# Software-pipelined pairwise-dot-product kernel: loop boundary moved by one further unit on PE and the two copy engines, and reuse of the pair buffer signalled by the Pool engine

A Trainium2 kernel in raw Bass, reviewed for correctness before it was run.

## The reference

~~~python
import numpy as np
import jax
import jax.numpy as jnp
def _softmax(x, axis=-1):
    return jax.nn.softmax(x, axis=axis)
def _gelu(x):
    return jax.nn.gelu(x, approximate=True)
def _silu(x):
    return jax.nn.silu(x)
def _sigmoid(x):
    return jax.nn.sigmoid(x)
def _layernorm(x, axis=-1, eps=1e-05):
    m = jnp.mean(x, axis=axis, keepdims=True)
    v = jnp.var(x, axis=axis, keepdims=True)
    return (x - m) / jnp.sqrt(v + eps)
def _scatter_add(tgt, idx, src, axis=0):
    return tgt.at[idx].add(src)
def _segment_sum(src, seg, n):
    return jax.ops.segment_sum(src, seg, n)
kernel_name = 'mk_rec_standalone_d1_rec_r8_b642ab'
def setup_inputs(seed: int=0):
    np.random.seed(seed)
    _w = jnp.asarray
    def _rec_inputs():
        import jax
        import jax.numpy as jnp
        _rk = jax.random.key(seed)
        r_embeddings = 8.78143e-05 + 1.00007 * jax.random.normal(jax.random.fold_in(_rk, 1), (2048, 27, 128), jnp.float32)
        return r_embeddings
    r_embeddings = _rec_inputs()
    def _L0_rec_setup():
        import jax, jax.numpy as jnp
        import numpy as np
        NUM_FEATURES = 27
        FEATURE_DIM = 128
        BATCH = 2048
        _TRIU_I, _TRIU_J = np.triu_indices(NUM_FEATURES, k=1)
        key = jax.random.key(seed)
        embeddings = jax.random.normal(key, (BATCH, NUM_FEATURES, FEATURE_DIM), dtype=jnp.float32)
        return {'embeddings': embeddings}
    _L0_rec_all = _L0_rec_setup()
    _L0_rec_in = {k: v for k, v in _L0_rec_all.items() if k in ()}
    del _L0_rec_all
    return {'r_embeddings': r_embeddings}
def reference(r_embeddings):
    import jax
    import jax.numpy as jnp
    def _L0_rec_ref(embeddings):
        import jax, jax.numpy as jnp
        import numpy as np
        NUM_FEATURES = 27
        FEATURE_DIM = 128
        BATCH = 2048
        _TRIU_I, _TRIU_J = np.triu_indices(NUM_FEATURES, k=1)
        B = embeddings.shape[0]
        interactions = jnp.einsum('bfd,bgd->bfg', embeddings, embeddings)
        flat_interactions = interactions[:, _TRIU_I, _TRIU_J]
        flat_embeddings = embeddings.reshape(B, -1)
        return jnp.concatenate([flat_embeddings, flat_interactions], axis=1)
    y = _L0_rec_ref(r_embeddings)
    return y
_drawn_inputs = setup_inputs
def setup_inputs(seed=0):
    import zlib
    import numpy as np
    out = dict(_drawn_inputs(seed))
    spreads = {}
    factors = {}
    for name, (base, spread) in spreads.items():
        noise = np.random.default_rng([zlib.crc32(name.encode()), seed]).standard_normal(out[name].shape)
        drawn = base * np.exp(spread * noise) if base else spread * noise
        out[name] = jnp.asarray(drawn.astype(out[name].dtype))
    for name, factor in factors.items():
        out[name] = (out[name] * factor).astype(out[name].dtype)
    return out
~~~

## The kernel before

This version passed the check below.

~~~python
from contextlib import ExitStack
import concourse.bass as bass
from concourse import mybir
F32 = mybir.dt.float32
ALU = mybir.AluOpType
P = 128
QUAD = 32
GROUP = P // QUAD
TILES_PER_SUPER = 4
BANK = 512
def build(nc, x, out):
    batches, feats, dim = x.shape
    assert dim == P and feats <= QUAD and batches % (P * TILES_PER_SUPER) == 0
    flat = feats * dim
    n_pairs = feats * (feats - 1) // 2
    firsts = feats - 1
    supers = batches // (P * TILES_PER_SUPER)
    assert supers >= 2
    groups = P // GROUP
    units = 4
    gram_unit = groups // units
    assert gram_unit * P == 2 * BANK
    tr_cut = [(feats * u + units - 1) // units for u in range(units + 1)]
    turn_cut = [(firsts * u + units - 1) // units for u in range(units + 1)]
    pair_at = [f * firsts - f * (f - 1) // 2 for f in range(feats)]
    fills = TILES_PER_SUPER * units + units
    with ExitStack() as ctx:
        def sb(name, shape):
            return ctx.enter_context(nc.sbuf_tensor(name, shape, F32))
        def sem(name):
            return ctx.enter_context(nc.semaphore(name))
        ident = sb("ident", [P, P])
        tile_x = [sb(f"tile_x{s}", [P, feats, dim]) for s in range(TILES_PER_SUPER)]
        xT = [sb(f"xT{s}", [P, P, QUAD]) for s in range(2)]
        gram = sb("gram", [P, TILES_PER_SUPER * groups, firsts])
        pairs = sb("pairs", [P, GROUP, n_pairs])
        tr_ps = [ctx.enter_context(nc.psum_tensor(f"tr_ps{s}", [P, 2, BANK // P, P], F32)) for s in range(2)]
        gram_ps = [ctx.enter_context(nc.psum_tensor(f"gram_ps{s}", [P, gram_unit, P], F32)) for s in range(2)]
        ident_zero = sem("ident_zero")
        consts_ready = sem("consts_ready")
        first_chunk = [sem(f"first_chunk{u}") for u in range(units)]
        x_loaded = [sem(f"x_loaded{s}") for s in range(TILES_PER_SUPER)]
        x_stored = [sem(f"x_stored{s}") for s in range(TILES_PER_SUPER)]
        tr_filled = sem("tr_filled")
        tr_copied = [sem(f"tr_copied{s}") for s in range(2)]
        gram_filled = sem("gram_filled")
        gram_copied = [sem(f"gram_copied{s}") for s in range(2)]
        pairs_stored = sem("pairs_stored")
        def rows(ap, tile):
            return ap[bass.ds(tile * P, P)]
        def halves(u):
            f0, f1 = tr_cut[u], tr_cut[u + 1]
            mid = f0 + (f1 - f0) // 2
            return (f0, mid), (mid, f1)
        def tr_fill(i, pos):
            return pos % 2, fills // 2 * i + pos // 2
        def turn_pos(final):
            return TILES_PER_SUPER * units if final else fills + 1
        block = ctx.enter_context(nc.Block())
        @block.sync
        def _(sp):
            def load(tile, slot):
                sp.dma_start(tile_x[slot][:], rows(x, tile)).then_inc(x_loaded[slot], 16)
            def store(tile, slot):
                dst = rows(out, tile)[:, 0:flat].rearrange("p (f d) -> p f d", f=feats)
                sp.dma_start(dst, tile_x[slot][:]).then_inc(x_stored[slot], 16)
            for u in range(units):
                f0, f1 = tr_cut[u], tr_cut[u + 1]
                sp.dma_start(tile_x[0][:, f0:f1, :], x[0:P, f0:f1, :]).then_inc(first_chunk[u], 16)
            for s in range(1, TILES_PER_SUPER):
                load(s, s)
            for u in range(units):
                sp.wait_ge(first_chunk[u], 16)
            store(0, 0)
            with sp.Fori(0, supers - 1) as i:
                for m in range(1, TILES_PER_SUPER + 1):
                    slot, before = m % TILES_PER_SUPER, m - 1
                    sp.wait_ge(x_loaded[slot], 16 * i + 16)
                    store(4 * i + m, slot)
                    sp.wait_ge(tr_filled, fills * i + 4 * before + 4)
                    sp.wait_ge(x_stored[before], 16 * i + 16)
                    load(4 * i + m + 3, before)
            for m in range(1, TILES_PER_SUPER):
                sp.wait_ge(x_loaded[m], 16 * supers)
                store(4 * (supers - 1) + m, m)
            for s in range(TILES_PER_SUPER):
                sp.wait_ge(x_stored[s], 16 * supers)
        @block.gpsimd
        def _(pool):
            nc.gpsimd.memset(ident[:], 0.0).then_inc(ident_zero, 1)
            pool.wait_ge(ident_zero, 1)
            nc.gpsimd.affine_select(out=ident[:], in_=ident[:], compare_op=ALU.not_equal, fill=1.0, base=0,
                                    pattern=[[-1, P]], channel_multiplier=1).then_inc(consts_ready, 1)
            for s in range(2):
                nc.gpsimd.memset(xT[s][:, :, feats:QUAD], 0.0).then_inc(consts_ready, 1)
            def store_pairs(i, final):
                for u in (units - 2, units - 1):
                    slot, uses = tr_fill(i, turn_pos(final) + u)
                    pool.wait_ge(tr_copied[slot], 2 * (uses + 1))
                dst = out[bass.ds(i * (P * TILES_PER_SUPER), P * TILES_PER_SUPER)]
                dst = dst.rearrange("(t b) n -> t b n", b=GROUP)[:, :, flat:flat + n_pairs]
                pool.dma_start(dst, pairs[:]).then_inc(pairs_stored, 16)
            with pool.Fori(0, supers - 1) as i:
                store_pairs(i, False)
            store_pairs(supers - 1, True)
            pool.wait_ge(pairs_stored, 16 * supers)
        @block.tensor
        def _(pe):
            def transpose_unit(i, m, u):
                slot, uses = tr_fill(i, 4 * m + u)
                s = m % TILES_PER_SUPER
                pe.wait_ge(tr_copied[slot], 2 * uses)
                for half, (f0, f1) in enumerate(halves(u)):
                    for f in range(f0, f1):
                        last = nc.tensor.transpose(tr_ps[slot][:, half, f - f0, :], tile_x[s][:, f, :], ident[:])
                last.then_inc(tr_filled, 1)
            def gram_products(i, m, u):
                slot = u % 2
                pe.wait_ge(gram_copied[slot], 2 * (2 * (4 * i + m) + u // 2))
                src = xT[m % 2]
                for q in range(gram_unit):
                    b0 = (u * gram_unit + q) * GROUP
                    four = src[:, b0:b0 + GROUP, :]
                    last = nc.tensor.matmul(gram_ps[slot][:, q, 0:GROUP * firsts],
                                            four.rearrange("p b f -> p (b f)"), four[:, :, 0:firsts],
                                            start=True, stop=True)
                last.then_inc(gram_filled, 1)
            def wait_xT(i, m):
                for u in (units - 2, units - 1):
                    slot, uses = tr_fill(i, 4 * m + u)
                    pe.wait_ge(tr_copied[slot], 2 * (uses + 1))
            def turn_unit(i, u, final):
                slot, uses = tr_fill(i, turn_pos(final) + u)
                pe.wait_ge(tr_copied[slot], 2 * uses)
                for f in range(turn_cut[u], turn_cut[u + 1]):
                    n = f - turn_cut[u]
                    last = nc.tensor.transpose(tr_ps[slot][:, n // 4, n % 4, :], gram[:, :, f], ident[:])
                last.then_inc(tr_filled, 1)
            def supertile(i, final):
                for m in range(TILES_PER_SUPER):
                    for u in range(units):
                        if (m, u) != (0, 0):
                            if u == 0:
                                wait_xT(i, m)
                            gram_products(i, m, u)
                        ahead, v = m + 1 + (u + 1) // units, (u + 1) % units
                        if final and ahead >= TILES_PER_SUPER:
                            continue
                        if v == 0:
                            s = ahead % TILES_PER_SUPER
                            arrived = 16 * (ahead // TILES_PER_SUPER) + (0 if s == 0 else 16)
                            pe.wait_ge(x_loaded[s], 16 * i + arrived)
                        transpose_unit(i, ahead, v)
                if not final:
                    wait_xT(i, TILES_PER_SUPER)
                    gram_products(i, TILES_PER_SUPER, 0)
                for slot in range(2):
                    pe.wait_ge(gram_copied[slot], 2 * (2 * TILES_PER_SUPER * (i + 1)))
                for u in range(units):
                    turn_unit(i, u, final)
            pe.wait_ge(consts_ready, 3)
            for u in range(units):
                pe.wait_ge(first_chunk[u], 16)
                transpose_unit(0, 0, u)
            pe.wait_ge(x_loaded[1], 16)
            transpose_unit(0, 1, 0)
            wait_xT(0, 0)
            gram_products(0, 0, 0)
            with pe.Fori(0, supers - 1) as i:
                supertile(i, False)
            supertile(supers - 1, True)
        def copy_program(eng, copy, me):
            quads = (2 * me, 2 * me + 1)
            def copy_transposes(i, m, u):
                slot, _ = tr_fill(i, 4 * m + u)
                if u == 0 and not (isinstance(i, int) and 4 * i + m < 2):
                    eng.wait_ge(gram_filled, 16 * i + 4 * m - 4)
                eng.wait_ge(tr_filled, fills * i + 4 * m + u + 1)
                f0, f1 = halves(u)[me]
                copy(xT[m % 2][:, :, f0:f1],
                     tr_ps[slot][:, me, 0:f1 - f0, :].rearrange("p f b -> p b f")).then_inc(tr_copied[slot], 1)
            def copy_blocks(i, m, u):
                slot = u % 2
                eng.wait_ge(gram_filled, 16 * i + 4 * m + u + 1)
                t0 = (m % TILES_PER_SUPER) * groups + u * gram_unit
                for b in quads:
                    part = slice(b * QUAD, (b + 1) * QUAD)
                    last = copy(gram[part, t0:t0 + gram_unit, :],
                                gram_ps[slot][part, :, b * firsts:(b + 1) * firsts])
                last.then_inc(gram_copied[slot], 1)
            def copy_turns(i, u, final):
                slot, _ = tr_fill(i, turn_pos(final) + u)
                if u == 0:
                    eng.wait_ge(pairs_stored, 16 * i)
                eng.wait_ge(tr_filled, fills * i + turn_pos(final) + u + 1)
                mine = [f for f in range(turn_cut[u], turn_cut[u + 1]) if (f - turn_cut[u]) // 4 == me]
                for f in mine:
                    n = f - turn_cut[u]
                    src = tr_ps[slot][:, n // 4, n % 4, :].rearrange("p (b g) -> p b g", b=GROUP)
                    last = copy(pairs[:, :, pair_at[f]:pair_at[f] + firsts - f], src[:, :, f + 1:feats])
                last.then_inc(tr_copied[slot], 1)
            return copy_transposes, copy_blocks, copy_turns
        def run_copies(eng, copy, me):
            copy_transposes, copy_blocks, copy_turns = copy_program(eng, copy, me)
            def supertile(i, final):
                for m in range(TILES_PER_SUPER):
                    for u in range(units):
                        if (m, u) != (0, 0):
                            copy_blocks(i, m, u)
                        ahead, v = m + 1 + (u + 1) // units, (u + 1) % units
                        if final and ahead >= TILES_PER_SUPER:
                            continue
                        copy_transposes(i, ahead, v)
                for u in range(units):
                    copy_turns(i, u, final)
                if not final:
                    copy_blocks(i, TILES_PER_SUPER, 0)
            for u in range(units):
                copy_transposes(0, 0, u)
            copy_transposes(0, 1, 0)
            copy_blocks(0, 0, 0)
            with eng.Fori(0, supers - 1) as i:
                supertile(i, False)
            supertile(supers - 1, True)
        @block.vector
        def _(dve):
            run_copies(dve, nc.vector.tensor_copy, 0)
        @block.scalar
        def _(act):
            run_copies(act, nc.scalar.copy, 1)
def kernel(r_embeddings):
    import numpy as np
    import concourse.bacc as bacc
    from concourse.bass_utils import run_bass_kernel_spmd
    x = np.ascontiguousarray(r_embeddings)
    batches, feats, dim = x.shape
    width = feats * dim + feats * (feats - 1) // 2
    nc = bacc.Bacc("TRN2", target_bir_lowering=False, num_devices=1)
    x_dram = nc.dram_tensor("in_x_dram", x.shape, mybir.dt.from_np(x.dtype), kind="ExternalInput").ap()
    out_dram = nc.dram_tensor("out_dram", (batches, width), F32, kind="ExternalOutput").ap()
    build(nc, x_dram, out_dram)
    result = run_bass_kernel_spmd(nc, [{"in_x_dram": x}], core_ids=[0])
    return result.results[0]["out_dram"]
~~~

## The change

The change moves the seam of the supertile loop one unit further on. The transpose of unit (1,1) and the gram products of unit (0,1) now run in the prologue and at the tail of each non-final supertile, so PE, VectorE and ScalarE enter a trip with two gram units already done. Reuse of `pairs` is now signalled by `pairs_free`. The Pool engine raises it once at the start and again each time a store of the pairs in its loop has completed, and the copy engines wait on it instead of on the DMA's own semaphore.

~~~diff
--- before.py
+++ after.py
@@ -45,8 +45,9 @@
         tr_copied = [sem(f"tr_copied{s}") for s in range(2)]
         gram_filled = sem("gram_filled")
         gram_copied = [sem(f"gram_copied{s}") for s in range(2)]
         pairs_stored = sem("pairs_stored")
+        pairs_free = sem("pairs_free")
         def rows(ap, tile):
             return ap[bass.ds(tile * P, P)]
         def halves(u):
             f0, f1 = tr_cut[u], tr_cut[u + 1]
@@ -99,10 +100,13 @@
                     pool.wait_ge(tr_copied[slot], 2 * (uses + 1))
                 dst = out[bass.ds(i * (P * TILES_PER_SUPER), P * TILES_PER_SUPER)]
                 dst = dst.rearrange("(t b) n -> t b n", b=GROUP)[:, :, flat:flat + n_pairs]
                 pool.dma_start(dst, pairs[:]).then_inc(pairs_stored, 16)
+            pool.sem_inc(pairs_free, 1)
             with pool.Fori(0, supers - 1) as i:
                 store_pairs(i, False)
+                pool.wait_ge(pairs_stored, 16 * i + 16)
+                pool.sem_inc(pairs_free, 1)
             store_pairs(supers - 1, True)
             pool.wait_ge(pairs_stored, 16 * supers)
         @block.tensor
         def _(pe):
@@ -138,12 +142,14 @@
                 last.then_inc(tr_filled, 1)
             def supertile(i, final):
                 for m in range(TILES_PER_SUPER):
                     for u in range(units):
-                        if (m, u) != (0, 0):
+                        if (m, u) >= (0, 2):
                             if u == 0:
                                 wait_xT(i, m)
                             gram_products(i, m, u)
+                        if (m, u) < (0, 1):
+                            continue
                         ahead, v = m + 1 + (u + 1) // units, (u + 1) % units
                         if final and ahead >= TILES_PER_SUPER:
                             continue
                         if v == 0:
@@ -157,16 +163,21 @@
                 for slot in range(2):
                     pe.wait_ge(gram_copied[slot], 2 * (2 * TILES_PER_SUPER * (i + 1)))
                 for u in range(units):
                     turn_unit(i, u, final)
+                if not final:
+                    transpose_unit(i + 1, 1, 1)
+                    gram_products(i, TILES_PER_SUPER, 1)
             pe.wait_ge(consts_ready, 3)
             for u in range(units):
                 pe.wait_ge(first_chunk[u], 16)
                 transpose_unit(0, 0, u)
             pe.wait_ge(x_loaded[1], 16)
             transpose_unit(0, 1, 0)
             wait_xT(0, 0)
             gram_products(0, 0, 0)
+            transpose_unit(0, 1, 1)
+            gram_products(0, 0, 1)
             with pe.Fori(0, supers - 1) as i:
                 supertile(i, False)
             supertile(supers - 1, True)
         def copy_program(eng, copy, me):
@@ -190,9 +201,9 @@
                 last.then_inc(gram_copied[slot], 1)
             def copy_turns(i, u, final):
                 slot, _ = tr_fill(i, turn_pos(final) + u)
                 if u == 0:
-                    eng.wait_ge(pairs_stored, 16 * i)
+                    eng.wait_ge(pairs_free, i + 1)
                 eng.wait_ge(tr_filled, fills * i + turn_pos(final) + u + 1)
                 mine = [f for f in range(turn_cut[u], turn_cut[u + 1]) if (f - turn_cut[u]) // 4 == me]
                 for f in mine:
                     n = f - turn_cut[u]
@@ -204,22 +215,28 @@
             copy_transposes, copy_blocks, copy_turns = copy_program(eng, copy, me)
             def supertile(i, final):
                 for m in range(TILES_PER_SUPER):
                     for u in range(units):
-                        if (m, u) != (0, 0):
+                        if (m, u) >= (0, 2):
                             copy_blocks(i, m, u)
+                        if (m, u) < (0, 1):
+                            continue
                         ahead, v = m + 1 + (u + 1) // units, (u + 1) % units
                         if final and ahead >= TILES_PER_SUPER:
                             continue
                         copy_transposes(i, ahead, v)
                 for u in range(units):
                     copy_turns(i, u, final)
                 if not final:
                     copy_blocks(i, TILES_PER_SUPER, 0)
+                    copy_transposes(i + 1, 1, 1)
+                    copy_blocks(i, TILES_PER_SUPER, 1)
             for u in range(units):
                 copy_transposes(0, 0, u)
             copy_transposes(0, 1, 0)
             copy_blocks(0, 0, 0)
+            copy_transposes(0, 1, 1)
+            copy_blocks(0, 0, 1)
             with eng.Fori(0, supers - 1) as i:
                 supertile(i, False)
             supertile(supers - 1, True)
         @block.vector
~~~

## The check

The check is the build for the chip, then a run in the instruction-level simulator with its race detector on. The run must end, and the outputs must be finite and agree with the reference within bounds. The ways it can end:

A. it passes
B. a data race: two accesses to the same memory (SBUF, PSUM or DRAM) that nothing orders, a PSUM bank conflict among them
C. a semaphore race: a wait that different increments can meet, or an increment or clear that is not ordered with a wait and can change what the wait sees
D. deadlock or hang: instructions wait on each other for ever, whether the build finds the cycle, the simulator stops, or the run times out
E. NaN or inf turns up in an output or on the way
F. wrong values: finite, but they differ from the reference by more than the check allows
G. a read of memory that was never written or still holds another tile's data, or an access out of bounds
H. the build refuses the kernel: no space, an operand or instruction that the hardware rules do not allow, or a check of the builder such as low-precision accumulation
I. the chip stops the program with an error

## The review, before the run

The input is [2048, 27, 128], so `supers` = 4, `units` = 4 and `fills` = 20. Each Fori runs for i = 0, 1, 2, and `supertile(3, True)` follows.

**Order of transposes on PE.** `tr_fill` numbers fills as 20i + pos, and the order of issue must match.
- The prologue issues 0–4, then G0, then `transpose_unit(0, 1, 1)` = 5, then G1.
- In a trip, (0,0) hits `continue`, (0,1) issues only fill 6, (0,2) issues G2 and fill 7, and so on to fill 20.
- The turns take 21–24. The tail `transpose_unit(i + 1, 1, 1)` is 20(i+1)+5 = 20i+25, followed by G(16i+17).
- The next trip starts at 20i+26. The final trip runs fills 6–15 and turns 16–19 in its own numbering.

No fill is repeated or dropped, and the dynamic stream equals the old one.

**Copy engines.** Their stream rotates in the same way: turns, `copy_blocks(i, 4, 0)`, `copy_transposes(i + 1, 1, 1)`, `copy_blocks(i, 4, 1)`.
- The tail transpose copy waits `tr_filled` >= 20(i+1)+6, which is exactly fill 20i+25.
- The tail block copy waits `gram_filled` >= 16i+18, which is G(16i+17). Its `t0` is 0·32+8, the same as for unit (0,1).
- `isinstance(i, int)` is reached only for u == 0, so the symbolic `i + 1` does not matter there.

**PSUM reuse.**
- Fill 5 waits `tr_copied[1]` >= 4, met by the copies of fills 1 and 3.
- Tail fill 20i+25 has uses = 10i+12, so it waits 20i+24 on slot 1. That is met after turn 20i+23 is copied.
- `gram_products(i, 4, 1)` waits `gram_copied[1]` >= 16(i+1), the same value as for (i+1, 0, 1).
- The four two-bank tensors fill the eight banks. VectorE and ScalarE read different banks of `tr_ps` and different quadrants of `gram_ps`.

**`gram` overwritten while the turns read it.** Block (4,0) is copied after `copy_turns`, which has waited for the last turn's `tr_filled`. Block (4,1) comes later on the same engine and also needs a gram issued on PE after the turns. This is safe.

**`xT`.** The tail writes xT[1]. `copy_transposes(i, 5, 0)`, earlier on the same engine, waited `gram_filled` >= 16i+16, so tile 3's products are done. Tail G17 reads xT[0], which `wait_xT(i, 4)` covers.

**`tile_x`.** Fill 20i+25 reads slot 1 after the `x_loaded[1]` wait made for fill 20i+20. SP reloads that slot only at `tr_filled` >= 20(i+1)+8, beyond this fill.

**`pairs` and `pairs_free`.** This place deserves the least trust, since the protocol is new.
- `pool.sem_inc(pairs_free, 1)` gives 1. Trip i adds one after `pool.wait_ge(pairs_stored, 16 * i + 16)`, giving i+2.
- The copiers wait `i + 1`, that is 1, 2, 3, 4. The Pool supplies 1 + 3 = 4, so the final supertile is served.
- The chain is DMA read, `pairs_stored`, Pool wait, increment, copier wait, write.
- The trap the Trainium skill describes on its PSUM page is a sequencer increment that follows an engine instruction still in flight. It does not apply: the increment follows a wait on the DMA's completion.
- Only the Pool increments it. The step to i+2 follows the `tr_copied` waits for both engines' last turns, hence both engines' earlier waits, so no increment runs ahead of a wait.
- Only one pairs DMA is in flight at a time, so 16(i+1) names one transfer.

**Deadlock.** The Pool waits for turn copies, which wait for an earlier store, so there is no cycle. In the prologue, CT5 needs T5, T5 needs CT3, and CB1 needs G1. All are issued in that order.

**Build.** `i + 1` feeds the same kind of affine expression that was already in use. One semaphore is added. `sem_inc` as a standalone engine instruction is the only new builder call, and a small risk remains there.

**Values and initialisation.** Layouts, pads, slices and fp32 arithmetic are untouched. `gram` is fully written before the turns read it.

Chances: A 0.88, B 0.03, C 0.03, D 0.02, E 0.005, F 0.01, G 0.005, H 0.015, I 0.005.

Forecast: A

## The result

The version passed the check.

## An earlier try

An earlier version of this change failed with a data race:

~~~text
PsumBankConflict: PSUM bank conflict (core 0): DVE READ(tr_ps1) and the earlier PE WRITE(tr_ps1) both use PSUM bank 2, partitions 0-31, and nothing orders them: the earlier instruction is PE instruction #307 and engine DVE is only synchronized with PE instructions through #298. Two engines may not access one 2048-byte PSUM bank within the same 32-partition quadrant at the same time, reads included and whether or not their bytes overlap (here partitions 0-127 on PE and 0-127 on DVE): the bank is one single-ported RAM per partition and the hardware does not arbitrate. On trn2 the NEFF runs to completion and NRT reports TRAINIUM_NC_ERROR_TYPE_PSUM_COLLISION (NRT_EXEC_COMPLETED_WITH_ERR, code 1004), a colliding read can return corrupted data and a colliding Activation or DVE write is mostly dropped; measured for every pairing of a PE write, an Activation read or write and a DVE read or write in one block, clean across quadrants and across banks. Order the two with a semaphore wait, or put them on different banks. (neuron-cc's scheduler fences such pairs, in a pass concourse does not run; Tile serializes the accesses to each PSUM bank.)
[cut]
~~~

From that version to this one:

~~~diff
--- before.py
+++ after.py
@@ -165,7 +165,7 @@
                 for u in range(units):
                     turn_unit(i, u, final)
                 if not final:
-                    transpose_unit(i, TILES_PER_SUPER + 1, 1)
+                    transpose_unit(i + 1, 1, 1)
                     gram_products(i, TILES_PER_SUPER, 1)
             pe.wait_ge(consts_ready, 3)
             for u in range(units):
@@ -228,7 +228,7 @@
                     copy_turns(i, u, final)
                 if not final:
                     copy_blocks(i, TILES_PER_SUPER, 0)
-                    copy_transposes(i, TILES_PER_SUPER + 1, 1)
+                    copy_transposes(i + 1, 1, 1)
                     copy_blocks(i, TILES_PER_SUPER, 1)
             for u in range(units):
                 copy_transposes(0, 0, u)
~~~

## Which parts matter

Each of these was run through the same check:

- the change without its part at lines 103 to 142 (from `with pool.Fori(0, supers - 1) as i:`) of the kernel before: failed with a data race ("PsumBankConflict: PSUM bank conflict (core 0): DVE READ(gram_ps1) and the earlier PE WRITE(gram_ps1) both use PSUM bank 6, partitions 0-31, and nothing orders them: the earlier instruction is PE instruction #61 and engine DVE is only synchronized with PE instructions through #57. Two engines may not access one 2048-byte PSUM bank within the same 32-partition quadrant at the same time, reads included and whether or not their bytes overlap (here partitions 0-127 on PE and 0-31 on DVE): the bank is one single-ported RAM per partition and the hardware does n")
- the change without its part at lines 194 to 210 (from `eng.wait_ge(pairs_stored, 16 * i)`) of the kernel before: failed with a data race ("RaceCondition: Single-core race (core 0) / WRITE(xT1) without proper synchronization with prior op WRITE(xT1) which is Activation instruction #8, but this WRITE is only synchronized with Activation instructions through #4. / Prior Instruction I-1293 : ACT TensorCopy wait:S[tr_filled]>=6 out=[dt.float32@xT1_set+10:[[4096, 128], [32, 128], [1, 4]]] in=[dt.float32@tr_ps1_set+512:[[1024, 128], [1, 128], [128, 4]]]  update:S[tr_copied1]++1")

## Why

Measured against the old kernel, the PE and copy streams do not change in order. Before, one trip ended with gram unit (4,0) and the turns, and the next trip opened with transpose (1,1) and gram (0,1). Now those two units stand at the tail of the trip, and once in the prologue. What can break is the numbering of the moved units, a unit done twice at the seam, and the new `pairs_free` handshake.

**Numbering of the tail transpose.** This is where the earlier try failed. In a non-final trip `turn_pos` returns `fills + 1` = 21, so the turns take positions 21 to 24. `transpose_unit(i, TILES_PER_SUPER + 1, 1)` also computes position 21, which belongs to turn unit 0. It gives use 10i+10 of slot 1, so PE waits for 20i+20. `transpose_unit(i + 1, 1, 1)` gives use 10(i+1)+2 and waits for 20i+24, which needs the copies of fill 20i+23.

The message agrees with a count of PE instructions, waits left out. The prologue holds 27+7+8+7+8 = 57. Trip 0 adds 101 transposes (fills 6 to 20) and 120 matmuls, reaching #278. The turns take 7, 6, 7 and 6, and turn unit 2 ends at #298. The tail transposes are #305 to #311, and #307 is the last one in the first half of `tr_ps1`, bank 2. A VectorE that is synchronized through #298 is copying turn unit 2. Nothing therefore kept PE from overwriting fill 23 before VectorE had read it.

The copy side of that try carried the same slip. It waited `tr_filled` >= 20i+22 where fill 20i+25 needs 20i+26, and the last turn had already guaranteed 20i+25. No run isolated that half.

**No unit done twice on PE.** `if (m, u) >= (0, 2):` keeps a trip from repeating gram (0,1). In the run without lines 103 to 142, the old guard repeats it in trip 0 as #58 to #65. Its wait on `gram_copied[1]` is for 0, so nothing holds it. Matmuls #58 to #61 fill the first bank of `gram_ps1`. The message names #61 and bank 6, with VectorE synchronized through #57, the last prologue matmul.

**No unit done twice on the copy engines.** In the run without lines 194 to 210, the prior write is ACT instruction #8. Counting four copies of tile 0, one for (1,0), two block copies, then (1,1), #8 is the prologue's `copy_transposes(0, 1, 1)`; its `wait:S[tr_filled]>=6` agrees. The second write to `xT1` is the repeat at (0,0) of trip 0. Its wait for `tr_filled` >= 6 is already met, and the engine is synchronized only through the copies of tile 0.

**`pairs` reuse.** The Pool engine waits `pool.wait_ge(pairs_stored, 16 * i + 16)` and then increments, so the count reaches i+2 only after store i has completed. The copiers wait `i + 1`, which is 1 to 4. The Pool supplies 1 before the loop and 3 inside it. Dropping the first increment would leave the waits one short (not run).

**What is not settled.** Both left-out parts bundle `pairs_free` lines with a stream guard, and both failed on the guard in trip 0. No run shows what `pairs_free` alone protects. The kernel before passed with the direct wait on `pairs_stored`, so nothing shows that the replacement was needed.

## On a chip

No run of this kernel on a chip is shown, so its timing there and any gain from moving the seam stay open. The Trainium skill's PSUM page says the hardware does not arbitrate bank collisions, so on a chip `tr_ps` and `gram_ps` are protected by the semaphore waits in the code and by the two copy engines reading different banks or quadrants.

## The review in hindsight

The forecast was right. Two steps decided it. The first is the check that "the dynamic stream equals the old one", which reduces the change to its seam. The second is the calculation "Tail fill 20i+25 has uses = 10i+12, so it waits 20i+24 on slot 1". That is the number the earlier try had wrong by 4, and the matching copy wait of 20(i+1)+6 was worked out as well.

The shown runs do not settle the ranking. The review named `pairs` and `pairs_free` as the place that deserves the least trust. The shown failures all lie at the rotated seam: the number of the tail transpose and the units a trip must skip. The review verified the seam numbers and said that the turns take 21–24, but did not spell out that this is why the tail needs `i + 1`.

## What to carry to other kernels

When work is moved across a loop boundary, recompute its buffer slot, its use count and both waits from the number it has in the issue order. Another spelling of the same unit may name a position that other work in the trip already holds. Then check that the trip skips exactly the units that the prologue and the tail now do, on every engine. Where semaphores only count up, a repeated unit meets waits that were satisfied the first time, so those waits do not hold it back.
